# A change to a kernel

A Trainium2 kernel in Tile for eight cores. Each change is traced through the code before it is run; then its result is given, and at the end why.

## The inputs

From the reference program:

~~~python
kernel_name = 'mk_seq_preln_d1_jaxref_r4_7b0c52'
~~~

The reference program's inputs, by name, type and shape, before any split over the cores:

~~~text
L0_attn_x: bfloat16 [2, 2048, 256]
L0_attn_Wq: bfloat16 [256, 256]
L0_attn_Wk: bfloat16 [256, 256]
L0_attn_Wv: bfloat16 [256, 256]
L0_attn_Wb: bfloat16 [256, 4]
L0_attn_conv_q: bfloat16 [256, 1, 4]
L0_attn_conv_k: bfloat16 [256, 1, 4]
L0_attn_conv_v: bfloat16 [256, 1, 4]
L0_attn_g: bfloat16 [64]
L0_attn_Wo: bfloat16 [256, 256]
L0_ffn_centroids: bfloat16 [8, 256]
L0_ffn_routing_bias: bfloat16 [8]
L0_ffn_Wfc_r: bfloat16 [8, 1024, 256]
L0_ffn_Wproj_r: bfloat16 [8, 256, 1024]
L0_ffn_Wfc_sh: bfloat16 [2, 1024, 256]
L0_ffn_Wproj_sh: bfloat16 [2, 256, 1024]
~~~

## The kernel

This version passes the check below. Parts that the changes do not touch are left out, as marked.

~~~python
import numpy as np
import ml_dtypes
import concourse.bass as bass
from concourse import mybir
AF = mybir.ActivationFunctionType
ALU = mybir.AluOpType
AX = mybir.AxisListType
BF = mybir.dt.bfloat16
F32 = mybir.dt.float32
GROUPS = [list(range(8))]
def input_shard_spec():
    c8 = ("core_a", "core_b", "hbm")
    return {
        "L0_ffn_Wfc_r": (c8, None, None),
        "L0_ffn_Wproj_r": (c8, None, None),
        "L0_ffn_Wfc_sh": ("core_a", ("core_b", "hbm"), None),
        "L0_ffn_Wproj_sh": ("core_a", None, ("core_b", "hbm")),
    }
def _consts():
    i = np.arange(128)
    I, J = i[:, None], i[None, :]
    b64 = (I // 64) == (J // 64)
    c = {}
    c["ident"] = np.eye(128)
    c["head"] = b64.astype(float)
    c["ones"] = np.ones((128, 128))
    hi = float(np.float32(ml_dtypes.bfloat16(64e-5)))
    c["he_hi"] = b64 * hi
    c["he_lo"] = b64 * (64e-5 - hi)
    low = ((I // 64) == (J // 64)) & (J < I)
    m8 = ((I // 8) == (J // 8)) & (J < I)
    c["nl8"] = -(m8.astype(float))
    c["nu8"] = -(m8.T.astype(float))
    c["off8t"] = -((low & ((I // 16) == (J // 16)) & ((I // 8) != (J // 8))).T.astype(float))
    c["off16"] = -((low & ((I // 16) != (J // 16))).astype(float))
    c["idm2"] = -2 * np.eye(128)
    c["tri"] = (I < J).astype(float)
    c["sel4"] = np.stack([(i == r) for r in (0, 1, 64, 65)], 1).astype(float)
    c["chunk2"] = np.stack([(i // 64 == r) for r in (0, 1)], 1).astype(float)
    off = {}
    cols = []
    pos = 0
    for k, v in c.items():
        off[k] = (pos, v.shape[1])
        cols.append(v)
        pos += v.shape[1]
    return np.concatenate(cols, 1).astype(ml_dtypes.bfloat16), off
def _percore():
    t = np.zeros((8, 128, 48), np.float32)
    for r in range(8):
        b, s = r // 4, r % 4
        for q in range(8):
            m = 1.0 if (q // 4 == b and q < r) else 0.0
            t[r, :, 16 + q] = m if q else 0.0
            t[r, :, 24 + q] = m
            t[r, :, 32 + q] = (1.0 - m) if q else 0.0
        t[r, :, 8] = 1.0 if s > 0 else 0.0
        t[r, :, 40] = 1.0
        t[r, :, 41] = 1.0 if b == 1 else 0.0
        t[r, :, 42] = -3.0
    return t.reshape(8 * 128, 48)
def kernel(tc, ins, outs):
    nc = tc.nc
    x = ins["L0_attn_x"][:, :, :].flatten_outer_dims()
    cnp, coff = _consts()
    cdram = nc.inline_tensor(cnp, name="kconst")
    pdram = nc.inline_tensor(_percore(), name="kpercore")
    pid = nc.sync.partition_id()
    with (
        tc.sbuf_pool(name="sb", bufs=1) as sb,
        tc.psum_pool(name="ps", bufs=8) as pp,
    ):
        _n = [0]
        TAGS = {"ksq": "s1", "Ysb": "s1", "xn": "s2", "Pk": "s2", "diag": "s3", "lr0": "s3", "qkvT": "s4", "lr1": "s4"}
        KEEP = ("x", "pc", "cst", "x2", "xf", "xfT", "wgt", "acc", "ob", "g_sh", "g_fc0", "g_fc1", "g_pj0", "g_pj1")
        at_cm = tc.sbuf_pool(name="at", bufs=1)
        at = at_cm.__enter__()
        def T(shape, dt=BF, name="t"):
            _n[0] += 1
            return (sb if name in KEEP else at).tile(shape, dt, name=f"{name}_{_n[0]}", tag=TAGS.get(name, f"{name}_{_n[0]}"))
        def P(shape, dt=F32):
            _n[0] += 1
            return pp.tile(shape, dt, name=f"ps_{_n[0]}", tag="b")
        def H(shape, dt=F32):
            _n[0] += 1
            return pp.tile(shape, dt, name=f"ph_{_n[0]}", tag="b")
        E = mybir.EngineType
        ms = tc.manual_schedule(engines={E.PE, E.Activation, E.DVE, E.Pool})
        ms.__enter__()
        wsrc = T([128, 512], BF, "wsrc")
        nc.gpsimd.memset(wsrc[:], 0.0)
        mv = T([128, 5, 2], F32, "mv")
        nc.gpsimd.memset(mv[:], 1.0)
        eps = T([128, 1], F32, "eps")
        nc.gpsimd.memset(eps[:], 1e-5)
        z0 = T([128, 1], F32, "z0")
        nc.gpsimd.memset(z0[:], 0.0)
        x_sb = T([128, 4, 256], BF, "x")
        idt = T([128, 128], BF, "idt")
        cw_b = T([128, 3, 2, 4], BF, "cwb")
        wqkv = T([128, 3, 2, 256], BF, "wqkv")
        xh = T([3, 256], BF, "xh")
        pc = T([128, 48], F32, "pc")
        wb = T([128, 2, 4], BF, "wb")
        cst = T([128, cnp.shape[1]], BF, "cst")
        fs_n = T([128, 2, 256], BF, "fsn")
        ps_n = T([128, 2, 256], BF, "psn")
# ... lines 108 to 110 left out
        g_b = T([128, 1], BF, "gb")
        cent = T([8, 256], BF, "cent")
        rb_b = T([128, 8], BF, "rbb")
        def ld_cw(i, q):
            q.dma_start(out=cw_b[:, i], in_=ins["L0_attn_conv_" + "qkv"[i]][:, :, :].rearrange("(k p) o j -> p k (o j)", p=128))
        def ld_w(i, q):
            q.dma_start(out=wqkv[:, i], in_=ins["L0_attn_W" + "qkv"[i]][:, :].rearrange("(k p) c -> p k c", p=128))
        nc.scalar.dma_start(out=idt[:], in_=cdram[:, 0:128])
        ld_cw(1, nc.scalar)
        ld_w(1, nc.scalar)
        for hf in range(2):
            nc.sync.dma_start(out=x_sb[:, 2 * hf:2 * hf + 2],
                              in_=x[bass.ds(pid * 512 + 256 * hf, 256), :].rearrange("(t p) d -> p t d", p=128))
        nc.sync.dma_start(out=xh[:], in_=x[bass.ds((pid * 512 + 4093) % 4096, 3), :])
        ld_cw(2, nc.gpsimd)
        ld_cw(0, nc.gpsimd)
        ld_w(2, nc.sync)
        nc.sync.dma_start(out=pc[:], in_=pdram[:, :][bass.ds(pid * 128, 128), :])
        ld_w(0, nc.sync)
        nc.sync.dma_start(out=fs_n[:], in_=ins["L0_ffn_Wfc_sh"][0].rearrange("(t p) d -> p t d", p=128))
        nc.sync.dma_start(out=ps_n[:], in_=ins["L0_ffn_Wproj_sh"][0].rearrange("(t p) f -> p t f", p=128))
        nc.sync.dma_start(out=fr_n[:], in_=ins["L0_ffn_Wfc_r"][0].rearrange("(t p) d -> p t d", p=128))
        nc.sync.dma_start(out=cst[:, 128:], in_=cdram[:, 128:])
        nc.sync.dma_start(out=pr_n[:], in_=ins["L0_ffn_Wproj_r"][0].rearrange("(t p) f -> p t f", p=128))
        def C(k):
            o, w = coff[k]
            return cst[:, o:o + w]
        ident = idt[:]
        nc.scalar.preload_act_table_set("natural_log_exp_and_others")
        def warm(n, dep=None):
            wps = P([128, 512])
            for i in range(n):
                nc.tensor.matmul(wps[:], wsrc[:, 0:128], wsrc[:], start=True, stop=True)
        warm(16)
        def cp(eng, out, in_):
            if eng is nc.scalar:
                eng.copy(out, in_)
            else:
                eng.tensor_copy(out, in_)
        I32 = mybir.dt.int32
        def rsqrt(out, xin, n, np_=128, iters=2):
            y = T([128, n], F32, "nr_y")
# ... lines 153 to 155 left out
            V = nc.vector
            V.tensor_scalar(y.bitcast(I32), xin.bitcast(I32), 1, None, ALU.logical_shift_right)
            V.tensor_scalar(y.bitcast(I32), y.bitcast(I32), -1, 0x5F3759DF, ALU.mult, ALU.add)
            V.tensor_scalar(a, xin, -0.5, None, ALU.mult)
            for it in range(iters):
                V.tensor_tensor(t, y, y, ALU.mult)
                V.tensor_tensor(t, t, a, ALU.mult)
                V.scalar_tensor_tensor(out if it == iters - 1 else y, t, 1.5, y, ALU.add, ALU.mult)
        diag = T([128, 3, 2, 4, 128], BF, "diag")
        cw = T([128, 4], F32, "cw")
        nc.gpsimd.tensor_copy(cw[:], cw_b[:, 1, 0])
        for j in range(4):
            nc.scalar.activation(diag[:, 1, 0, j], ident, AF.Copy, scale=cw[:, j:j + 1])
        def diag_pool(i, ct):
            n = len(ct)
            nc.gpsimd.tensor_tensor(diag[:, i, ct[0]:ct[-1] + 1].rearrange("p a b c -> p (a b) c"),
                                    ident.unsqueeze(1).to_broadcast([128, 4 * n, 128]),
                                    cw_b[:, i, ct[0]:ct[-1] + 1].rearrange("p a b -> p (a b)").unsqueeze(2).to_broadcast([128, 4 * n, 128]),
                                    ALU.mult)
        diag_pool(1, (1,))
        diag_pool(2, (0, 1))
        diag_pool(0, (0, 1))
        nc.gpsimd.dma_start(out=wb[:], in_=ins["L0_attn_Wb"][:, :].rearrange("(k p) c -> p k c", p=128))
        nc.gpsimd.dma_start(out=wo_b[:], in_=ins["L0_attn_Wo"][:, :].rearrange("(k p) c -> p k c", p=128))
        for h in range(2):
            nc.gpsimd.dma_start(out=g_b[64 * h:64 * h + 64, :], in_=ins["L0_attn_g"][:].unsqueeze(1))
        nc.gpsimd.dma_start(out=cent[:], in_=ins["L0_ffn_centroids"][:, :])
        nc.gpsimd.dma_start(out=rb_b[:], in_=ins["L0_ffn_routing_bias"][:].partition_broadcast(128))
# ... lines 184 to 210 left out
        s_pj = T([128, 8, 256], BF, "s_pj")
        def w_sh(eng):
            pt = P([128, 2, 256], BF)
            for k in range(2):
                for f in range(2):
                    nc.tensor.transpose(pt[:, k, f * 128:f * 128 + 128], fs_n[:, f, k * 128:k * 128 + 128], ident)
            cp(eng, s_sh[:, 0], pt[:])
            pt = P([128, 2, 256], BF)
            for f in range(2):
                for k in range(2):
                    nc.tensor.transpose(pt[:, f, k * 128:k * 128 + 128], ps_n[:, k, f * 128:f * 128 + 128], ident)
            cp(eng, s_sh[:, 1], pt[:])
        def w_fc(k, eng):
            for h in range(2):
                pt = P([128, 4, 128], BF)
                for f in range(4):
                    nc.tensor.transpose(pt[:, f], fr_n[:, 4 * h + f, k * 128:k * 128 + 128], ident)
                cp(eng, s_fc[:, k, h * 512:h * 512 + 512], pt[:].rearrange("p f c -> p (f c)"))
        def w_pj(h, eng):
            pt = P([128, 2, 256], BF)
            for f in range(2):
                for k in range(2):
                    nc.tensor.transpose(pt[:, f, k * 128:k * 128 + 128], pr_n[:, k, (2 * h + f) * 128:(2 * h + f) * 128 + 128], ident)
            cp(eng, s_pj[:, 2 * h:2 * h + 2], pt[:])
        g_sh = T([128, 8, 1024], BF, "g_sh")
        g_fc = [T([128, 8, 1024], BF, "g_fc%d" % k) for k in range(2)]
        g_pj = [T([128, 8, 1024], BF, "g_pj%d" % k) for k in range(2)]
        bc_list = [(g_sh, s_sh[:].rearrange("p a b c -> p (a b c)")),
                   (g_fc[0], s_fc[:, 0]), (g_fc[1], s_fc[:, 1]),
                   (g_pj[0], s_pj[:, 0:4].rearrange("p a b -> p (a b)")),
                   (g_pj[1], s_pj[:, 4:8].rearrange("p a b -> p (a b)"))]
        def gather(dst, src):
            with tc.collective(replica_groups=GROUPS, shared_outs=[dst[:]], sems=1) as cc:
                (recv,) = cc.sems
                inc = cc.remote_dma_broadcast_einops(dst[:], src, remote_sem=recv, repeat="R p f -> S p R f")
                cc.wait_inc(recv, 16, acquire=[dst[:]])
# ... lines 247 to 277 left out
        beta = T([128, 16], F32, "beta")
        def h64(ap):
            return ap.rearrange("p t (h d) -> p (t h) d", h=4)
        def bc(ap, n):
            return ap.unsqueeze(2).to_broadcast([128, n, 64])
        def conv_tok(i, hf, dst):
            pk = P([128, 2, 256])
            for t2 in range(2):
                t = 2 * hf + t2
                for ct in range(2):
                    for j in range(4):
                        nc.tensor.matmul(pk[:, t2, ct * 128:ct * 128 + 128],
                                         qkvT[:, i, ct, t * 128 + j + 1:t * 128 + j + 129], diag[:, i, ct, j],
                                         start=(j == 0), stop=(j == 3))
            nc.scalar.activation(dst[:, 2 * hf:2 * hf + 2], pk[:], AF.Silu)
        for hf in (1, 0):
# ... lines 294 to 304 left out
        for hf in range(2):
# ... lines 306 to 327 left out
        gather(*bc_list[1])
        def H2():
            return H([128, 2, 128])
        def sq(name):
            return [T([128, 2, 128], BF, name + str(s)) for s in range(2)]
        L8, L8T, G, o8T, o16 = sq("L8"), sq("L8T"), sq("G"), sq("o8T"), sq("o16")
        AA = []
# ... lines 335 to 362 left out
        for s in range(2):
            nc.gpsimd.tensor_tensor(o16[s][:], AA[s][1][:], M2(C("off16")), ALU.mult)
        def mm(out, terms):
            for t in range(2):
                for n, (l, r) in enumerate(terms):
                    lt = l[:, t] if len(l.shape) == 3 else l
                    rt = r[:, t] if len(r.shape) == 3 else r
                    nc.tensor.matmul(out[:, t], lt, rt, start=(n == 0), stop=(n == len(terms) - 1))
        def stage(d1, t1, d2=None, t2=None):
            for s in range(2):
                p1 = H2()
# ... lines 374 to 389 left out
        Y, Q4T = sq("Y"), sq("Q4T")
        stage(Q4T, lambda s: [(P2[s][:], P2T[s][:]), (ident, ident)], Y, lambda s: [(P2T[s][:], G[s][:]), (ident, G[s][:])])
        X, XT = sq("X8"), sq("X8T")
        stage(X, lambda s: [(Q4T[s][:], Y[s][:])], XT, lambda s: [(Y[s][:], Q4T[s][:])])
        g32 = T([128, 1], F32, "g32")
        nc.vector.tensor_copy(g32[:], g_b[:])
        rb = T([128, 8], F32, "rb")
        nc.vector.tensor_copy(rb[:], rb_b[:])
        wo = T([128, 2, 256], BF, "wo")
        nc.vector.tensor_scalar(wo[:], wo_b[:], g32[:, 0:1], None, ALU.mult)
        Pm = sq("Pm")
        stage(Pm, lambda s: [(o8T[s][:], X[s][:])])
        D, DT = sq("D"), sq("DT")
        stage(DT, lambda s: [(Pm[s][:], XT[s][:]), (ident, XT[s][:])], D, lambda s: [(XT[s][:], Pm[s][:]), (ident, X[s][:])])
        N, NT = sq("N"), sq("NT")
        stage(N, lambda s: [(DT[s][:], o16[s][:])], NT, lambda s: [(o16[s][:], DT[s][:])])
        Q2T, Y2 = sq("Q2T"), sq("Y2")
        stage(Q2T, lambda s: [(N[s][:], NT[s][:]), (ident, ident)], Y2, lambda s: [(NT[s][:], D[s][:]), (ident, D[s][:])])
        Xf = sq("Xf")
        for s in range(2):
            p1 = H2()
            mm(p1, [(Q2T[s][:], Y2[s][:])])
            (nc.scalar.mul(Xf[s][:], p1[:], 3.0) if s == 0 else nc.vector.tensor_scalar(Xf[s][:], p1[:], 3.0, None, ALU.mult))
        Ysb = T([128, 4, 256], BF, "Ysb")
        Pk = T([128, 4, 256], BF, "Pk")
        Pv = T([128, 4, 256], BF, "Pv")
        pco = H([128, 2, 2, 8])
        pys = []
        for t in range(4):
            py = H([128, 256])
            nc.tensor.matmul(py[:], Xf[t // 2][:, t % 2], kn[:, t], start=True, stop=False)
            nc.tensor.matmul(py[:], C("idm2"), kn[:, t], start=False, stop=True)
            pys.append(py)
        for t in range(4):
            nc.scalar.copy(Ysb[:, t], pys[t][:])
            pv_eng = nc.gpsimd if t < 2 else nc.vector
            nc.vector.tensor_tensor(Pk[:, t], Ysb[:, t], kb[:, t], ALU.mult)
            pv_eng.tensor_tensor(Pv[:, t], Ysb[:, t], vb[:, t], ALU.mult)
        tc.keep_in_program_order(nc.scalar.preload_act_table_set("natural_log_exp_and_others"))
        for t in range(4):
            for ab, src in ((0, Pk), (1, Pv)):
                for ct in range(2):
                    nc.tensor.matmul(pco[:, ab, ct, 2 * t:2 * t + 2], src[:, t, ct * 128:ct * 128 + 128], C("chunk2"),
                                     start=True, stop=True)
        ca = T([128, 2, 8], F32, "ca")
        cb = T([128, 2, 8], F32, "cb")
        cAB = T([128, 2, 2, 9], F32, "cAB")
        cA, cB = cAB[:, 0], cAB[:, 1]
        zer = T([128, 8], F32, "zer")
        nc.gpsimd.memset(zer[:], 0.0)
        nc.gpsimd.memset(cA[:, :, 0:1], 1.0)
        nc.gpsimd.memset(cB[:, :, 0:1], 0.0)
        nc.vector.tensor_scalar(ca[:], pco[:, 0], -1.0, 1.0, ALU.mult, ALU.add)
        nc.vector.tensor_copy(cb[:], pco[:, 1])
        for ct in range(2):
            nc.vector.tensor_tensor_scan(cA[:, ct, 1:9], ca[:, ct], zer[:], 1.0, ALU.mult, ALU.add)
        for ct in range(2):
            nc.vector.tensor_tensor_scan(cB[:, ct, 1:9], ca[:, ct], cb[:, ct], 0.0, ALU.mult, ALU.add)
        exd = T([128, 8, 4], F32, "exd")
        with tc.collective(replica_groups=GROUPS, shared_outs=[exd[:]], sems=1) as cc:
            (recv,) = cc.sems
            inc = cc.remote_dma_broadcast_einops(exd[:], cAB[:].rearrange("p a c n -> p (a c) n")[:, :, 8], remote_sem=recv,
                                                 repeat="R p f -> S p R f")
            cc.wait_inc(recv, 16, acquire=[exd[:]])
        def spec(ap):
            return ap.rearrange("p k (n c) -> p k n c", c=64)[:, :, :, 0:2]
        pqs = H([128, 2, 16])
        for ct in range(2):
            nc.tensor.matmul(pqs[:, ct].rearrange("p (n c) -> p n c", c=2), C("head"),
                             qe[:, ct].rearrange("p (n c) -> p n c", c=64)[:, :, 0:2], start=True, stop=True)
        rqf = rq[:].rearrange("p k n c -> p (k n c)")
        nc.scalar.activation(rqf, pqs[:].rearrange("p k n -> p (k n)"), AF.Ln, bias=z0[:, 0:1], scale=1.0)
        nc.scalar.activation(rqf, rqf, AF.Exp, scale=-0.5)
        pvs = H([128, 2, 16])
        for ct in range(2):
            for t in range(4):
                nc.tensor.matmul(pvs[:, ct, 4 * t:4 * t + 4], vb[:, t, ct * 128:ct * 128 + 128], C("sel4"), start=True, stop=True)
        qn = T([128, 2, 8, 2], F32, "qn")
        nc.vector.tensor_tensor(qn[:], spec(qT[:]), rq[:], ALU.mult)
# ... lines 469 to 472 left out
        for ct in range(2):
            nc.tensor.matmul(pal[:], C("ones"), sp[:, ct].rearrange("p n c -> p (n c)"), start=(ct == 0), stop=(ct == 1))
        wu = T([128, 2, 2, 8, 2], F32, "wu")
        nc.vector.tensor_copy(wu[:, 0], spec(kbT[:]))
        nc.vector.tensor_copy(wu[:, 1], pvs[:].rearrange("p k (n c) -> p k n c", c=2))
        nc.vector.memset(spec(qe[:]), 1.0 / 64)
        al = T([128, 8, 3], F32, "al")
        nc.vector.tensor_tensor(al[:], pal[:].rearrange("p (n c) -> p n c", c=3), pc[:, 40:43].unsqueeze(1).to_broadcast([128, 8, 3]), ALU.mult)
        w4 = wu[:].rearrange("p i k n c -> p (i k) n c")
        tmp8 = T([128, 4, 8], F32, "tmp8")
        nc.vector.tensor_tensor(tmp8[:], w4[:, :, :, 0], al[:, :, 2].unsqueeze(1).to_broadcast([128, 4, 8]), ALU.mult)
        nc.vector.tensor_tensor(w4[:, :, :, 1], w4[:, :, :, 1], tmp8[:], ALU.add)
        for i in range(2):
            nc.vector.tensor_tensor(wu[:, i], wu[:, i], al[:, :, 0:2].unsqueeze(1).to_broadcast([128, 2, 8, 2]), ALU.mult)
        adds = wu[:, 1]
        nc.vector.tensor_tensor(spec(qT[:]), qn[:], wu[:, 0], ALU.subtract)
        w_fc(1, nc.scalar)
        gather(*bc_list[2])
        w_pj(0, nc.scalar)
        w_pj(1, nc.scalar)
        gather(*bc_list[3])
        w_pj(2, nc.scalar)
        w_pj(3, nc.scalar)
        gather(*bc_list[4])
        ev = exd[:].rearrange("p r (a c) -> p a c r", a=2)
        fAB = T([128, 2, 2, 8], F32, "fAB")
        for a in range(2):
            nc.vector.tensor_tensor(fAB[:, a], ev[:, a], pc[:, 16 + 8 * a:24 + 8 * a].unsqueeze(1).to_broadcast([128, 2, 8]), ALU.mult)
        nc.vector.tensor_tensor(fAB[:, 0], fAB[:, 0], pc[:, 32:40].unsqueeze(1).to_broadcast([128, 2, 8]), ALU.add)
        sS = T([128, 2, 8], F32, "sS")
        Sd = T([128, 2, 8], F32, "Sd")
        nc.vector.tensor_tensor_scan(sS[:].rearrange("p c r -> p (c r)"), fAB[:, 0].rearrange("p c r -> p (c r)"),
                                     fAB[:, 1].rearrange("p c r -> p (c r)"), 0.0, ALU.mult, ALU.add)
        for ct in range(2):
            nc.vector.scalar_tensor_tensor(Sd[:, ct], cA[:, ct, 0:8], sS[:, ct, 7:8], cB[:, ct, 0:8], ALU.mult, ALU.add)
        ou = [T([128, 2, 256], BF, "ou%d" % i) for i in range(2)]
        osq = [T([128, 2, 256], BF, "osq%d" % i) for i in range(2)]
        oh = [T([128, 2, 256], BF, "oh%d" % i) for i in range(2)]
        lr = [T([128, 2, 256], F32, "lr%d" % i) for i in range(2)]
        lb = [T([128, 2, 256], BF, "lb%d" % i) for i in range(2)]
        x2p = []
        st2 = T([128, 4, 6], F32, "st2")
        mv2 = T([128, 4, 2], F32, "mv2")
        ve2 = T([128, 4], F32, "ve2")
        rs2 = T([128, 4], F32, "rs2")
        for hf in range(2):
            n4 = slice(4 * hf, 4 * hf + 4)
            nc.vector.tensor_tensor(ou[hf][:].rearrange("p k (n c) -> p k n c", c=64),
                                    qT[:, :, 256 * hf:256 * hf + 256].rearrange("p k (n c) -> p k n c", c=64),
                                    Sd[:, :, n4].unsqueeze(3).to_broadcast([128, 2, 4, 64]), ALU.mult)
            so = ou[hf][:].rearrange("p k (n c) -> p k n c", c=64)[:, :, :, 0:2]
            nc.vector.tensor_tensor(so, so, adds[:, :, n4], ALU.add)
            nc.vector.tensor_tensor(osq[hf][:], ou[hf][:], ou[hf][:], ALU.mult)
        for hf in range(2):
            pss = P([128, 2, 256])
            nc.tensor.matmul(pss[:], C("he_hi"), qe[:, :, 256 * hf:256 * hf + 256], start=True, stop=False)
            nc.tensor.matmul(pss[:], C("he_lo"), qe[:, :, 256 * hf:256 * hf + 256], start=False, stop=False)
            nc.tensor.matmul(pss[:], C("head"), osq[hf][:], start=False, stop=True)
            nc.scalar.activation(lr[hf][:], pss[:], AF.Ln, bias=z0[:, 0:1], scale=1.0 / 64)
            nc.scalar.activation(lb[hf][:], lr[hf][:], AF.Exp, scale=-0.5)
            nc.vector.tensor_tensor(oh[hf][:], ou[hf][:], lb[hf][:], ALU.mult)
        for hf in range(2):
            pw = P([128, 2, 256])
            x2p.append(pw)
            for t2 in range(2):
                t = 2 * hf + t2
                nc.tensor.matmul(pw[:, t2], ident, x_sb[:, t], start=True, stop=False)
                for ct in range(2):
                    nc.tensor.matmul(pw[:, t2], oh[hf][:, ct, t2 * 128:t2 * 128 + 128], wo[:, ct], start=False, stop=(ct == 1))
            h2 = slice(2 * hf, 2 * hf + 2)
            for t in (2 * hf, 2 * hf + 1):
                nc.vector.bn_stats(st2[:, t], pw[:, t % 2])
                nc.vector.bn_aggr(mv2[:, t], st2[:, t])
            nc.scalar.activation(rs2[:, h2], mv2[:, h2, 1], AF.Ln, bias=eps[:, 0:1])
            nc.scalar.activation(rs2[:, h2], rs2[:, h2], AF.Exp, scale=-0.5)
        tc.keep_in_program_order(nc.scalar.preload_act_table_set("gelu_and_others"))
        xf = T([128, 4, 256], F32, "xf")
        xfb = T([128, 4, 256], BF, "xfb")
        xfl = T([128, 4, 256], BF, "xfl")
        xfT = T([128, 2, 512], BF, "xfT")
        xlT = T([128, 2, 512], BF, "xlT")
        pts = [H([128, 2, 128], BF) for t in range(4)]
        def xfb_t(t):
            nc.vector.tensor_scalar(xfb[:, t], x2p[t // 2][:, t % 2], mv2[:, t, 0:1], rs2[:, t:t + 1], ALU.subtract, ALU.mult)
            for k in range(2):
                nc.tensor.transpose(pts[t][:, k], xfb[:, t, k * 128:k * 128 + 128], ident)
        def xfT_t(t):
            nc.vector.tensor_copy(xfT[:, :, 128 * t:128 * t + 128], pts[t][:])
        xfb_t(0)
        xfb_t(1)
        xfT_t(0)
        xfb_t(2)
        xfT_t(1)
        xfb_t(3)
        xfT_t(2)
        xfT_t(3)
        acc = T([128, 4, 256], F32, "acc")
        for t in range(4):
            nc.vector.tensor_scalar(xf[:, t], x2p[t // 2][:, t % 2], mv2[:, t, 0:1], rs2[:, t:t + 1], ALU.subtract, ALU.mult)
            nc.gpsimd.tensor_tensor(xfl[:, t], xf[:, t], xfb[:, t], ALU.subtract)
        for hf in range(2):
            nc.vector.tensor_tensor(acc[:, 2 * hf:2 * hf + 2], x2p[hf][:], xf[:, 2 * hf:2 * hf + 2], ALU.add)
        for t in range(4):
            pt = H([128, 2, 128], BF)
            for k in range(2):
                nc.tensor.transpose(pt[:, k], xfl[:, t, k * 128:k * 128 + 128], ident)
            nc.vector.tensor_copy(xlT[:, :, 128 * t:128 * t + 128], pt[:])
        ms.__exit__(None, None, None)
        cT = T([128, 2, 8], BF, "cT")
        pt = H([128, 2, 8], BF)
        for k in range(2):
            nc.tensor.transpose(pt[:, k], cent[:, k * 128:k * 128 + 128], ident[0:8, 0:8])
        nc.vector.tensor_copy(cT[:], pt[:])
        pr = H([128, 4, 8])
        for t in range(4):
            for n, (a, k) in enumerate(((xfT, 0), (xfT, 1), (xlT, 0), (xlT, 1))):
                nc.tensor.matmul(pr[:, t], a[:, k, t * 128:t * 128 + 128], cT[:, k], start=(n == 0), stop=(n == 3))
        raw = T([128, 4, 8], F32, "raw")
        nc.vector.tensor_copy(raw[:], pr[:])
        bal = T([128, 4, 8], F32, "bal")
        nc.vector.tensor_tensor(bal[:], raw[:], rb[:].unsqueeze(1).to_broadcast([128, 4, 8]), ALU.add)
        mx = T([128, 4, 8], F32, "mx")
        for t in range(4):
            nc.vector.max(mx[:, t], bal[:, t])
        sel = T([128, 4, 8], F32, "sel")
        nc.vector.tensor_tensor(sel[:], bal[:], mx[:, :, 1:2].to_broadcast([128, 4, 8]), ALU.is_ge)
        sg = T([128, 4, 8], F32, "sg")
        nc.scalar.activation(sg[:], raw[:], AF.Tanh, scale=0.5)
        nc.vector.tensor_scalar(sg[:], sg[:], 0.5, 0.5, ALU.mult, ALU.add)
        sm = T([128, 4, 8], F32, "sm")
        nc.vector.tensor_tensor(sm[:], sg[:], sel[:], ALU.mult)
        smx = T([128, 4], F32, "smx")
        nc.vector.reduce_max(smx[:], sm[:], axis=AX.X)
        nc.vector.tensor_tensor(sm[:], sg[:], smx[:].unsqueeze(2).to_broadcast([128, 4, 8]), ALU.subtract)
        nc.scalar.activation(sm[:], sm[:], AF.Exp)
        nc.vector.tensor_tensor(sm[:], sm[:], sel[:], ALU.mult)
        ssum = T([128, 4], F32, "ssum")
        nc.vector.reduce_sum(ssum[:], sm[:], axis=AX.X)
        nc.vector.reciprocal(ssum[:], ssum[:])
        wgt = T([128, 4, 8], F32, "wgt")
        nc.vector.tensor_tensor(wgt[:], sm[:], ssum[:].unsqueeze(2).to_broadcast([128, 4, 8]), ALU.mult)
        at_cm.__exit__(None, None, None)
        wk_cm = tc.sbuf_pool(name="wk", bufs=2, reuse_waits="tile")
        wk = wk_cm.__enter__()
        def fc_w(e, k, f):
            if e < 8:
                return g_fc[k][:, e, f * 128:f * 128 + 128]
            r = (e - 8) * 4 + f // 2
            return g_sh[:, r, k * 256 + (f % 2) * 128:k * 256 + (f % 2) * 128 + 128]
        def pj_w(e, f):
            if e < 8:
                return g_pj[f // 4][:, e, (f % 4) * 256:(f % 4) * 256 + 256]
            r = (e - 8) * 4 + f // 2
            return g_sh[:, r, 512 + (f % 2) * 256:512 + (f % 2) * 256 + 256]
        for e in (8, 9, 0, 1, 2, 3, 4, 5, 6, 7):
            h = wk.tile([128, 8, 512], BF, name="h", tag="h")
            for f in range(8):
                p1 = P([128, 512])
                for k in range(2):
                    nc.tensor.matmul(p1[:], fc_w(e, k, f), xfT[:, k], start=(k == 0), stop=(k == 1))
                nc.scalar.activation(h[:, f], p1[:], AF.Gelu)
            for t in range(4):
                p2 = P([128, 256])
                for f in range(8):
                    nc.tensor.matmul(p2[:], h[:, f, t * 128:t * 128 + 128], pj_w(e, f), start=(f == 0), stop=(f == 7))
                if e >= 8:
                    nc.vector.tensor_tensor(acc[:, t], p2[:], acc[:, t], ALU.add)
                else:
                    nc.vector.scalar_tensor_tensor(acc[:, t], p2[:], wgt[:, t, e:e + 1], acc[:, t], ALU.mult, ALU.add)
        ob = T([128, 4, 256], BF, "ob")
        nc.vector.tensor_copy(ob[:], acc[:])
        of = wk.tile([128, 8, 1024], BF, name="of", tag="of", bufs=1)
        with tc.collective(replica_groups=GROUPS, shared_outs=[of[:]], sems=1) as cc:
            (recv,) = cc.sems
            cc.remote_dma_broadcast_einops(of[:], ob[:].rearrange("p t d -> p (t d)"), remote_sem=recv, repeat="R p f -> S p R f")
            cc.wait_inc(recv, 16, acquire=[of[:]])
        ofl = outs[0][:, :, :].flatten_outer_dims().rearrange("(r t p) d -> p r t d", r=8, p=128)
        nc.sync.dma_start(out=ofl, in_=of[:].rearrange("p r (t d) -> p r t d", t=4))
        wk_cm.__exit__(None, None, None)
~~~

## The check

Each version is built for the chip and then run in the instruction-level simulator with its race detector on. The run must end, and the outputs must be finite and agree with the reference within bounds. A version can fail by a data race, a semaphore race, a deadlock, NaN or inf, wrong values, a read of memory that it has not written, or a refusal by the build. The simulator fills memory that was never written with NaN and refuses most reads of bytes that still belong to an earlier tile. Tile gives a tile its slot at its first write; tiles of one tag take their slots in the order in which the code first writes them, while other ready work may be reordered; a deadlock over slots is found when the kernel is built.

## Change 1, to the kernel above

~~~diff
--- before.py
+++ after.py
@@ -35,6 +35,9 @@
     c["off16"] = -((low & ((I // 16) != (J // 16))).astype(float))
     c["idm2"] = -2 * np.eye(128)
     c["tri"] = (I < J).astype(float)
+    c["iota1"] = np.tile(np.arange(1, 129), (128, 1))
+    c["iota129"] = np.tile(np.arange(129, 257), (128, 1))
+    c["io8"] = np.tile(np.arange(8), (128, 4))
     c["sel4"] = np.stack([(i == r) for r in (0, 1, 64, 65)], 1).astype(float)
     c["chunk2"] = np.stack([(i // 64 == r) for r in (0, 1)], 1).astype(float)
     off = {}
@@ -72,7 +75,7 @@
     ):
         _n = [0]
         TAGS = {"ksq": "s1", "Ysb": "s1", "xn": "s2", "Pk": "s2", "diag": "s3", "lr0": "s3", "qkvT": "s4", "lr1": "s4"}
-        KEEP = ("x", "pc", "cst", "x2", "xf", "xfT", "wgt", "acc", "ob", "g_sh", "g_fc0", "g_fc1", "g_pj0", "g_pj1")
+        KEEP = ("x", "pc", "cst", "idt", "xf", "xfb", "xfT", "cent", "rb", "mv2", "rs2", "s_pj", "ob", "acc", "g_sh", "g_fc0", "g_fc1", "g_pj0", "g_pj1")
         at_cm = tc.sbuf_pool(name="at", bufs=1)
         at = at_cm.__enter__()
         def T(shape, dt=BF, name="t"):
@@ -493,7 +496,6 @@
         gather(*bc_list[3])
         w_pj(2, nc.scalar)
         w_pj(3, nc.scalar)
-        gather(*bc_list[4])
         ev = exd[:].rearrange("p r (a c) -> p a c r", a=2)
         fAB = T([128, 2, 2, 8], F32, "fAB")
         for a in range(2):
@@ -548,9 +550,7 @@
         tc.keep_in_program_order(nc.scalar.preload_act_table_set("gelu_and_others"))
         xf = T([128, 4, 256], F32, "xf")
         xfb = T([128, 4, 256], BF, "xfb")
-        xfl = T([128, 4, 256], BF, "xfl")
         xfT = T([128, 2, 512], BF, "xfT")
-        xlT = T([128, 2, 512], BF, "xlT")
         pts = [H([128, 2, 128], BF) for t in range(4)]
         def xfb_t(t):
             nc.vector.tensor_scalar(xfb[:, t], x2p[t // 2][:, t % 2], mv2[:, t, 0:1], rs2[:, t:t + 1], ALU.subtract, ALU.mult)
@@ -566,54 +566,12 @@
         xfb_t(3)
         xfT_t(2)
         xfT_t(3)
-        acc = T([128, 4, 256], F32, "acc")
-        for t in range(4):
-            nc.vector.tensor_scalar(xf[:, t], x2p[t // 2][:, t % 2], mv2[:, t, 0:1], rs2[:, t:t + 1], ALU.subtract, ALU.mult)
-            nc.gpsimd.tensor_tensor(xfl[:, t], xf[:, t], xfb[:, t], ALU.subtract)
-        for hf in range(2):
-            nc.vector.tensor_tensor(acc[:, 2 * hf:2 * hf + 2], x2p[hf][:], xf[:, 2 * hf:2 * hf + 2], ALU.add)
-        for t in range(4):
-            pt = H([128, 2, 128], BF)
-            for k in range(2):
-                nc.tensor.transpose(pt[:, k], xfl[:, t, k * 128:k * 128 + 128], ident)
-            nc.vector.tensor_copy(xlT[:, :, 128 * t:128 * t + 128], pt[:])
-        ms.__exit__(None, None, None)
-        cT = T([128, 2, 8], BF, "cT")
-        pt = H([128, 2, 8], BF)
-        for k in range(2):
-            nc.tensor.transpose(pt[:, k], cent[:, k * 128:k * 128 + 128], ident[0:8, 0:8])
-        nc.vector.tensor_copy(cT[:], pt[:])
-        pr = H([128, 4, 8])
-        for t in range(4):
-            for n, (a, k) in enumerate(((xfT, 0), (xfT, 1), (xlT, 0), (xlT, 1))):
-                nc.tensor.matmul(pr[:, t], a[:, k, t * 128:t * 128 + 128], cT[:, k], start=(n == 0), stop=(n == 3))
-        raw = T([128, 4, 8], F32, "raw")
-        nc.vector.tensor_copy(raw[:], pr[:])
-        bal = T([128, 4, 8], F32, "bal")
-        nc.vector.tensor_tensor(bal[:], raw[:], rb[:].unsqueeze(1).to_broadcast([128, 4, 8]), ALU.add)
-        mx = T([128, 4, 8], F32, "mx")
-        for t in range(4):
-            nc.vector.max(mx[:, t], bal[:, t])
-        sel = T([128, 4, 8], F32, "sel")
-        nc.vector.tensor_tensor(sel[:], bal[:], mx[:, :, 1:2].to_broadcast([128, 4, 8]), ALU.is_ge)
-        sg = T([128, 4, 8], F32, "sg")
-        nc.scalar.activation(sg[:], raw[:], AF.Tanh, scale=0.5)
-        nc.vector.tensor_scalar(sg[:], sg[:], 0.5, 0.5, ALU.mult, ALU.add)
-        sm = T([128, 4, 8], F32, "sm")
-        nc.vector.tensor_tensor(sm[:], sg[:], sel[:], ALU.mult)
-        smx = T([128, 4], F32, "smx")
-        nc.vector.reduce_max(smx[:], sm[:], axis=AX.X)
-        nc.vector.tensor_tensor(sm[:], sg[:], smx[:].unsqueeze(2).to_broadcast([128, 4, 8]), ALU.subtract)
-        nc.scalar.activation(sm[:], sm[:], AF.Exp)
-        nc.vector.tensor_tensor(sm[:], sm[:], sel[:], ALU.mult)
-        ssum = T([128, 4], F32, "ssum")
-        nc.vector.reduce_sum(ssum[:], sm[:], axis=AX.X)
-        nc.vector.reciprocal(ssum[:], ssum[:])
-        wgt = T([128, 4, 8], F32, "wgt")
-        nc.vector.tensor_tensor(wgt[:], sm[:], ssum[:].unsqueeze(2).to_broadcast([128, 4, 8]), ALU.mult)
         at_cm.__exit__(None, None, None)
-        wk_cm = tc.sbuf_pool(name="wk", bufs=2, reuse_waits="tile")
+        wk_cm = tc.sbuf_pool(name="wk", bufs=1, reuse_waits="tile")
         wk = wk_cm.__enter__()
+        def W(shape, dt=BF, name="w", tag=None):
+            _n[0] += 1
+            return wk.tile(shape, dt, name=f"{name}_{_n[0]}", tag=tag or f"{name}_{_n[0]}")
         def fc_w(e, k, f):
             if e < 8:
                 return g_fc[k][:, e, f * 128:f * 128 + 128]
@@ -624,24 +582,232 @@
                 return g_pj[f // 4][:, e, (f % 4) * 256:(f % 4) * 256 + 256]
             r = (e - 8) * 4 + f // 2
             return g_sh[:, r, 512 + (f % 2) * 256:512 + (f % 2) * 256 + 256]
-        for e in (8, 9, 0, 1, 2, 3, 4, 5, 6, 7):
-            h = wk.tile([128, 8, 512], BF, name="h", tag="h")
+        io8 = C("io8").rearrange("p (t e) -> p t e", t=4)
+        hs = [W([128, 8, 512], BF, "hs%d" % i) for i in range(2)]
+        def fc1_sh(i):
             for f in range(8):
                 p1 = P([128, 512])
                 for k in range(2):
-                    nc.tensor.matmul(p1[:], fc_w(e, k, f), xfT[:, k], start=(k == 0), stop=(k == 1))
-                nc.scalar.activation(h[:, f], p1[:], AF.Gelu)
+                    nc.tensor.matmul(p1[:], fc_w(8 + i, k, f), xfT[:, k], start=(k == 0), stop=(k == 1))
+                nc.scalar.activation(hs[i][:, f], p1[:], AF.Gelu)
+        ya = []
+        def fc2_sh(i, ts):
+            for t in ts:
+                if i == 0 and t % 2 == 0:
+                    ya.append(P([128, 2, 256]))
+                for f in range(8):
+                    nc.tensor.matmul(ya[t // 2][:, t % 2], hs[i][:, f, t * 128:t * 128 + 128], pj_w(8 + i, f),
+                                     start=(i == 0 and t % 2 == 0 and f == 0), stop=False)
+        V = nc.vector
+        xfl = W([128, 4, 256], BF, "xfl")
+        xlT = W([128, 2, 512], BF, "xlT")
+        cT = W([128, 2, 8], BF, "cT")
+        for t in range(4):
+            V.tensor_scalar(xf[:, t], x2p[t // 2][:, t % 2], mv2[:, t, 0:1], rs2[:, t:t + 1], ALU.subtract, ALU.mult)
+            V.tensor_tensor(xfl[:, t], xf[:, t], xfb[:, t], ALU.subtract)
+        acc = T([128, 4, 256], F32, "acc")
+        for hf in range(2):
+            V.tensor_tensor(acc[:, 2 * hf:2 * hf + 2], x2p[hf][:], xf[:, 2 * hf:2 * hf + 2], ALU.add)
+        fc1_sh(0)
+        pc8 = H([128, 2, 8], BF)
+        for k in range(2):
+            nc.tensor.transpose(pc8[:, k], cent[:, k * 128:k * 128 + 128], ident[0:8, 0:8])
+        V.tensor_copy(cT[:], pc8[:])
+        for t in range(4):
+            pt = H([128, 2, 128], BF)
+            for k in range(2):
+                nc.tensor.transpose(pt[:, k], xfl[:, t, k * 128:k * 128 + 128], ident)
+            V.tensor_copy(xlT[:, :, 128 * t:128 * t + 128], pt[:])
+        pr = H([128, 4, 8])
+        for t in range(4):
+            for n, (a, k) in enumerate(((xfT, 0), (xfT, 1), (xlT, 0), (xlT, 1))):
+                nc.tensor.matmul(pr[:, t], a[:, k, t * 128:t * 128 + 128], cT[:, k], start=(n == 0), stop=(n == 3))
+        raw = W([128, 4, 8], F32, "raw")
+        bal = W([128, 4, 8], F32, "bal")
+        mx = W([128, 4, 8], F32, "mx")
+        mi = W([128, 4, 8], mybir.dt.uint32, "mi")
+        V.tensor_tensor(bal[:], pr[:], rb[:].unsqueeze(1).to_broadcast([128, 4, 8]), ALU.add)
+        V.tensor_copy(raw[:], pr[:])
+        for t in range(4):
+            V.max(mx[:, t], bal[:, t])
+        for t in range(4):
+            V.max_index(mi[:, t], mx[:, t], bal[:, t])
+        oh2 = W([128, 2, 4, 8], F32, "oh2")
+        for j in range(2):
+            V.tensor_tensor(oh2[:, j], io8, mi[:, :, j:j + 1].to_broadcast([128, 4, 8]), ALU.is_equal)
+        sel = W([128, 4, 8], BF, "sel")
+        V.tensor_tensor(sel[:], oh2[:, 0], oh2[:, 1], ALU.add)
+        fc1_sh(1)
+        pk = H([128, 6, 8])
+        for t in range(4):
+            nc.tensor.matmul(pk[:, t], C("tri"), sel[:, t], start=True, stop=(t % 2 == 0))
+            if t % 2:
+                nc.tensor.matmul(pk[:, t], C("ones"), sel[:, t - 1], start=False, stop=True)
+        for hf in range(2):
+            for t2 in range(2):
+                nc.tensor.matmul(pk[:, 4 + hf], C("ones"), sel[:, 2 * hf + t2], start=(t2 == 0), stop=(t2 == 1))
+        rank = W([128, 4, 8], F32, "rank")
+        V.scalar_tensor_tensor(rank[:], pk[:, 0:4], 1.0, sel[:], ALU.add, ALU.mult)
+        cntf = W([1, 2, 8], F32, "cntf")
+        cmax = W([1, 8], F32, "cmax")
+        reg = W([1, 16], mybir.dt.int32, "reg")
+        V.tensor_copy(cntf[:], pk[0:1, 4:6])
+        V.tensor_tensor(cmax[:], cntf[:, 0], cntf[:, 1], ALU.max)
+        V.tensor_scalar(reg[:, 0:8], cmax[:], 128.0, 1.0, ALU.min, ALU.max)
+        V.reduce_max(reg[:, 8:9], cmax[:], axis=AX.X)
+        S1 = [W([128, 8, 128], BF, "S%d" % t) for t in range(4)]
+        SW = [W([128, 8, 128], BF, "SW%d" % t) for t in range(4)]
+        def onehot(out, t, io):
+            V.tensor_tensor(out, io.unsqueeze(1).to_broadcast([128, 8, 128]),
+                            rank[:, t].unsqueeze(2).to_broadcast([128, 8, 128]), ALU.is_equal)
+        onehot(S1[0][:], 0, C("iota1"))
+        onehot(S1[1][:], 1, C("iota1"))
+        ohr = W([128, 2, 4, 8], F32, "ohr")
+        sg = W([128, 2, 4], F32, "sg")
+        w2 = W([128, 2, 4], F32, "w2")
+        V.tensor_tensor(ohr[:], oh2[:], raw[:].unsqueeze(1).to_broadcast([128, 2, 4, 8]), ALU.mult)
+        V.reduce_sum(sg[:].rearrange("p j t -> p (j t)"), ohr[:].rearrange("p j t e -> p (j t) e"), axis=AX.X)
+        nc.scalar.activation(sg[:], sg[:], AF.Tanh, scale=0.5)
+        V.tensor_tensor(w2[:, 0], sg[:, 0], sg[:, 1], ALU.subtract)
+        nc.scalar.activation(w2[:, 0], w2[:, 0], AF.Tanh, scale=0.25)
+        V.tensor_scalar(w2[:, 1], w2[:, 0], -0.5, 0.5, ALU.mult, ALU.add)
+        V.tensor_scalar(w2[:, 0], w2[:, 0], 0.5, 0.5, ALU.mult, ALU.add)
+        V.tensor_tensor(ohr[:], oh2[:], w2[:].unsqueeze(3).to_broadcast([128, 2, 4, 8]), ALU.mult)
+        wt = W([128, 4, 8], F32, "wt")
+        V.tensor_tensor(wt[:], ohr[:, 0], ohr[:, 1], ALU.add)
+        def weigh(t):
+            nc.gpsimd.tensor_tensor(SW[t][:], S1[t][:], wt[:, t].unsqueeze(2).to_broadcast([128, 8, 128]), ALU.mult)
+        weigh(0)
+        weigh(1)
+        onehot(S1[2][:], 2, C("iota1"))
+        onehot(S1[3][:], 3, C("iota1"))
+        weigh(2)
+        weigh(3)
+        gather(*bc_list[4])
+        fc2_sh(0, range(4))
+        _, ns = nc.values_load_multi_w_load_instructions(reg[0:1, 0:8], engines=[E.PE, E.DVE, E.Activation],
+                                                         min_val=1, max_val=128)
+        RR = []
+        for eng, m in ((nc.tensor, 2), (nc.scalar, 4), (nc.vector, 4)):
+            rs_ = [eng.shape_register(i) for i in range(8)]
+            for g in range(2):
+                eng.move_shape(rs_[4 * g:4 * g + 4], [[(1, ns[4 * g + i]), (128, m)] for i in range(4)])
+            RR.append(rs_)
+        RP, RA, RV = RR
+        yT = [W([128, 4, 128], BF, "yT%d" % i) for i in range(2)]
+        for i in range(2):
+            nc.gpsimd.memset(yT[i][:], 0.0)
+        xgs, hes, Ps, ys, pys = {}, {}, {}, {}, {}
+        def fl(ap):
+            return ap.rearrange("p a b c -> p (a b) c")
+        def ex_gather(e, S):
+            pg = P([128, 2, 2, 128])
+            for hf in range(2):
+                for k in range(2):
+                    for t2 in range(2):
+                        t = 2 * hf + t2
+                        nc.tensor.matmul(pg[:, k, hf], xfb[:, t, k * 128:k * 128 + 128], S[t][:, e],
+                                         start=(t2 == 0), stop=(t2 == 1))
+            xgs[e] = W([128, 2, 2, 128], BF, "xg", tag="xg%d" % (e % 3))
+            nc.scalar.activation(fl(xgs[e][:]).shape_from_register(RA[e]), fl(pg[:]).shape_from_register(RA[e]), AF.Copy)
+        def ex_fc1(e):
+            hes[e] = W([128, 8, 2, 128], BF, "he", tag="he%d" % (e % 2))
+            for f2 in range(4):
+                p1 = P([128, 2, 2, 128])
+                for f in range(2):
+                    for k in range(2):
+                        nc.tensor.matmul(p1[:, f].shape_from_register(RP[e]), fc_w(e, k, 2 * f2 + f),
+                                         xgs[e][:, k].shape_from_register(RP[e]), start=(k == 0), stop=(k == 1))
+                nc.scalar.activation(fl(hes[e][:, 2 * f2:2 * f2 + 2]).shape_from_register(RA[e]),
+                                     fl(p1[:]).shape_from_register(RA[e]), AF.Gelu)
+        def ex_fc2(e):
+            p2 = P([128, 2, 2, 128])
+            for k in range(2):
+                for f in range(8):
+                    nc.tensor.matmul(p2[:, k].shape_from_register(RP[e]), pj_w(e, f)[:, k * 128:k * 128 + 128],
+                                     hes[e][:, f].shape_from_register(RP[e]), start=(f == 0), stop=(f == 7))
+            V.tensor_copy(yT[e % 2][:].shape_from_register(RV[e]), fl(p2[:]).shape_from_register(RV[e]))
+        def ex_P(e, S):
+            pp_ = P([128, 4, 128], BF)
             for t in range(4):
-                p2 = P([128, 256])
-                for f in range(8):
-                    nc.tensor.matmul(p2[:], h[:, f, t * 128:t * 128 + 128], pj_w(e, f), start=(f == 0), stop=(f == 7))
-                if e >= 8:
-                    nc.vector.tensor_tensor(acc[:, t], p2[:], acc[:, t], ALU.add)
-                else:
-                    nc.vector.scalar_tensor_tensor(acc[:, t], p2[:], wgt[:, t, e:e + 1], acc[:, t], ALU.mult, ALU.add)
+                nc.tensor.transpose(pp_[:, t], S[t][:, e], ident)
+            Ps[e] = W([128, 4, 128], BF, "P", tag="P%d" % (e % 4))
+            V.tensor_copy(Ps[e][:], pp_[:])
+        def ex_ytr(e):
+            py = P([128, 2, 256], BF)
+            for hf in range(2):
+                for k in range(2):
+                    nc.tensor.transpose(py[:, hf, k * 128:k * 128 + 128], yT[e % 2][:, 2 * k + hf], ident)
+            ys[e] = W([128, 2, 256], BF, "y", tag="y%d" % (e % 2))
+            nc.scalar.copy(ys[e][:], py[:])
+        def ex_scatter(e):
+            for t in range(4):
+                nc.tensor.matmul(ya[t // 2][:, t % 2], Ps[e][:, t], ys[e][:, t // 2], start=False, stop=(e == 7 and t % 2 == 1))
+        fc2_sh(1, range(0, 2))
+        ex_gather(0, S1)
+        ex_gather(1, S1)
+        fc2_sh(1, range(2, 4))
+        for e in range(10):
+            if 2 <= e:
+                ex_ytr(e - 2)
+            if e < 8:
+                ex_fc1(e)
+                ex_P(e, SW)
+            if 2 <= e:
+                ex_scatter(e - 2)
+            if 1 <= e <= 8:
+                ex_fc2(e - 1)
+            if e + 2 < 8:
+                ex_gather(e + 2, S1)
+        big = nc.values_load(reg[0:1, 8:9], min_val=0, max_val=256)
+        with tc.If(big > 128):
+            for t in range(4):
+                onehot(S1[t][:], t, C("iota129"))
+                V.tensor_tensor(SW[t][:], S1[t][:], wt[:, t].unsqueeze(2).to_broadcast([128, 8, 128]), ALU.mult)
+            yx = [P([128, 2, 256]) for hf in range(2)]
+            for e in range(8):
+                pg = P([128, 2, 2, 128])
+                for hf in range(2):
+                    for k in range(2):
+                        for t2 in range(2):
+                            t = 2 * hf + t2
+                            nc.tensor.matmul(pg[:, k, hf], xfb[:, t, k * 128:k * 128 + 128], S1[t][:, e],
+                                             start=(t2 == 0), stop=(t2 == 1))
+                xg = W([128, 2, 2, 128], BF, "xg", tag="xg0")
+                V.tensor_copy(xg[:], pg[:])
+                he = W([128, 8, 2, 128], BF, "he", tag="he0")
+                for f2 in range(4):
+                    p1 = P([128, 2, 2, 128])
+                    for f in range(2):
+                        for k in range(2):
+                            nc.tensor.matmul(p1[:, f], fc_w(e, k, 2 * f2 + f), xg[:, k], start=(k == 0), stop=(k == 1))
+                    nc.scalar.activation(he[:, 2 * f2:2 * f2 + 2], p1[:], AF.Gelu)
+                p2 = P([128, 2, 2, 128])
+                for k in range(2):
+                    for f in range(8):
+                        nc.tensor.matmul(p2[:, k], pj_w(e, f)[:, k * 128:k * 128 + 128], he[:, f], start=(f == 0), stop=(f == 7))
+                V.tensor_copy(yT[0][:], fl(p2[:]))
+                pp_ = P([128, 4, 128], BF)
+                for t in range(4):
+                    nc.tensor.transpose(pp_[:, t], SW[t][:, e], ident)
+                Pe = W([128, 4, 128], BF, "P", tag="P0")
+                V.tensor_copy(Pe[:], pp_[:])
+                py = P([128, 2, 256], BF)
+                for hf in range(2):
+                    for k in range(2):
+                        nc.tensor.transpose(py[:, hf, k * 128:k * 128 + 128], yT[0][:, 2 * k + hf], ident)
+                ye = W([128, 2, 256], BF, "y", tag="y0")
+                V.tensor_copy(ye[:], py[:])
+                for t in range(4):
+                    nc.tensor.matmul(yx[t // 2][:, t % 2], Pe[:, t], ye[:, t // 2], start=(e == 0 and t % 2 == 0),
+                                     stop=(e == 7 and t % 2 == 1))
+            for hf in range(2):
+                V.tensor_tensor(acc[:, 2 * hf:2 * hf + 2], yx[hf][:], acc[:, 2 * hf:2 * hf + 2], ALU.add)
         ob = T([128, 4, 256], BF, "ob")
-        nc.vector.tensor_copy(ob[:], acc[:])
-        of = wk.tile([128, 8, 1024], BF, name="of", tag="of", bufs=1)
+        for hf in range(2):
+            V.tensor_tensor(ob[:, 2 * hf:2 * hf + 2], ya[hf][:], acc[:, 2 * hf:2 * hf + 2], ALU.add)
+        ms.__exit__(None, None, None)
+        of = W([128, 8, 1024], BF, "of")
         with tc.collective(replica_groups=GROUPS, shared_outs=[of[:]], sems=1) as cc:
             (recv,) = cc.sems
             cc.remote_dma_broadcast_einops(of[:], ob[:].rearrange("p t d -> p (t d)"), remote_sem=recv, repeat="R p f -> S p R f")
~~~

### Trace

1. The hunks in order.
   - `_consts`: adds `iota1`, `iota129` and `io8` to `cst`.
   - `KEEP`: adds `idt`, `xfb`, `cent`, `rb`, `mv2`, `rs2`, `s_pj`; drops `x2`, `wgt`.
   - `gather(*bc_list[4])` leaves its old place and returns after `weigh(3)`.
   - `xfl`, `xlT`, `xf`, `acc` and the router are removed from before the exit of pool `at`.
   - `wk` has bufs=1, with helper `W`.
   - New code after it: router with ranks, one-hot matrices, shape registers, a pipeline over eight experts, an `If` for overflow, and a new `ob`.
   - `ms.__exit__` moves to after `ob`.

2. Constants. `iota129` holds 129 to 256. bfloat16 has 8 significant bits, so integers to 256 are exact. `io8` is `np.tile(np.arange(8), (128, 4))`, shape [128, 32], and `rearrange("p (t e) -> p t e", t=4)` fits. Columns are 11*128 + 256 + 32 + 4 + 2 = 1702, and `C(k)` finds offsets from the dictionary. All lie past column 128, which `cst[:, 128:]` loads.

3. Lifetimes. Which old names are read after `at_cm.__exit__`? They are `xf`, `xfb`, `xfT`, `mv2`, `rs2`, `rb`, `cent`, `ident` (`idt`), `cst`, `s_pj` through `bc_list[4]`, and the gathered `g_sh`, `g_fc0`, `g_fc1`, `g_pj0`, `g_pj1`. All are in `KEEP`. `xf` is created before and first written after, in pool `sb`. `x2p` is PSUM. `wgt` has no reader left. `g_pj1` is written by the moved gather, and its first reader is `pj_w(e, f)` with f ≥ 4 and e < 8, in `ex_fc2(0)`; `fc2_sh` uses `g_sh`. The gather comes earlier in the code, so Tile sees write then read.

4. Space. `sb`: the five gathered buffers take 80 KiB; `xf`, `acc`, `s_pj` 4 KiB each; `cst` 3.4; `x`, `xfb`, `xfT`, `ob` 2 each; about 104 KiB. `wk`: `hs` 16, `xfl` and `xlT` 4, `S1` and `SW` 16, `yT` 2, `xg` 3, `he` 8, `P` 4, `y` 2, `of` 16; about 71 KiB plus small tiles. The sum near 177 KiB is well under 208.

5. Router. `V.tensor_tensor(bal[:], pr[:], rb...)` has one PSUM input, which VectorE allows. `max` and `max_index` give the two top indices in `mi[:, :, 0:2]`, and `oh2[:, j]` compares them with `io8`. The weights: the old code is softmax over two sigmoids, so w0 = sigmoid(s0 - s1). With s = 0.5 + 0.5·tanh(raw/2), w0 = 0.5 + 0.5·tanh(0.25(t0 - t1)). The code has `scale=0.5`, then the difference, then `scale=0.25`, and w1 is formed from `w2[:, 0]` before that is overwritten. The formulas agree.

6. Ranks. `tri` is I < J, so `tri.T @ sel` counts earlier tokens in the tile. Odd t adds `ones` times `sel[:, t - 1]`. Flags: t=0 start and stop; t=1 start, then stop on the second. Each group in bank `pk` ends before the next `start` clears the bits, so no open sum is lost. `rank = (pk + 1) * sel` runs 1 to 256 per half and is 0 for unselected tokens, which matches no iota value. `pk[:, 4 + hf]` gives counts, and `reg` holds min(max, 128) clipped up to 1, with the unclipped maximum in column 8.

7. Bank bits of `ya`. Four token tiles share two banks while accumulating for long. Does a second start wipe a partial sum? `start=(i == 0 and t % 2 == 0 and f == 0)` sets one start per bank. At t=1, f=0 the columns have clear bits from that start and are overwritten, then added to. This is the idiom the Trainium skill's PSUM page gives for groups with disjoint columns. `fc2_sh(1)` and every `ex_scatter` have `start=False`. `yx` uses the same form with `e == 0`.

8. Partial widths. Could an unwritten column be read? For expert e with count n, `xgs[e]` is written as 4 runs of n; `ex_fc1` reads 2 runs of n per k; `p1` and `hes[e]` have n; `p2` has n. Only `yT` is read whole, in `ex_ytr`. `nc.gpsimd.memset(yT[i][:], 0.0)` comes before, so columns past n are zero or an older expert's finite values. Rows of `Ps[e]` for ranks above the count are zero, so they contribute 0. With count 0, n is 1 and S selects nothing, so `xg` is 0. In the `If`, all tiles are written in full.

9. Layout. `yT` index is 2k + hf, from `fl(p2)` with a=k, b=hf. `ex_ytr` transposes `yT[..][:, 2 * k + hf]` into `py[:, hf, k*128..]`, giving rank by 256. `Ps[e][:, t]` is rank by token, so the scatter yields token by 256. `ys[e][:, t // 2]` picks the right half. `pj_w(e, f)[:, k*128..]` as stationary gives d by rank. All consistent.

10. Slots of shared tags. Code order is program order on PE, ACT, DVE and Pool.
    - e=0: fc1(0), P(0), gather(2) into `xg2`.
    - e=1: fc1(1), P(1), fc2(0) into `yT[0]`, gather(3) into `xg0`, whose last reader was fc1(0).
    - e=2: ytr(0), fc1(2) into `he0`, last read by fc2(0) at e=1; scatter(0); fc2(1).
    - e=4: P(4) reuses `P0`, last read by scatter(0) at e=2. `y0` from ytr(2) follows scatter(0).
    - e=9: ytr(7), scatter(7) with the stops; no fc2, since e ≤ 8.
    - `yT[0]` is rewritten by fc2(2) at e=3 after ytr(0) at e=2.
    Every reuse follows its last reader, so no slot cycle appears.

11. PSUM. Eight banks with tag `b`. `x2p` holds two until the `acc` adds on DVE, which precede every later DVE copy. `fc1_sh(0)` can take the remaining slots as ACT drains them. Then `ya` holds two to the end and six rotate; `ex_fc1` needs four in turn, each drained by ACT. In the `If`, `yx` takes two more and four rotate. DVE waits for PE only on work earlier in code, so no in-order wait points forward.

12. Pool and collectives. `weigh` reads `S1` and `wt`, both SBUF. The gather sits on all cores at the same place and outside the `If`, so a core that skips the `If` still takes part. `yT` memsets after it wait at most for an operation that needs nothing later. The `If` holds no collective.

13. Registers. `values_load_multi_w_load_instructions` reads `reg` after its DVE writers; Tile orders it. Twenty-four shape registers, eight per engine, are set before use. Whether the builder has so many is not covered by the Trainium skill. `big` is at most 256, which matches `max_val=256`; the `If` covers ranks 129 to 256.

14. Numerics. Expert outputs and weights are now rounded to bfloat16 before the scatter. The old `h` and weights were bfloat16 already, so the added rounding is of the size of the output's own. `acc` still starts as `x2p` plus `xf`, and `ob = ya + acc` has one PSUM input.

15. Weighing. No fault emerged. The riskiest access is the whole read of `yT` by `ex_ytr` after a write of only n columns; `nc.gpsimd.memset(yT[i][:], 0.0)` closes it. The residual risk lies in shape registers and the `If` inside the manual schedule. Forecast: it should pass.

Verdict before the run: it passes the check (chance of passing: 76 in 100).

### Result

The version deadlocked.

~~~text
concourse.bass_interp.DeadlockException: Deadlock detected!
Tile ps_368_1898 (needed by I-1887, BassTileConditionalBlock from kernel.py::763) is waiting for a slot of tag 'b' of pool 'ps' (bufs=8); only 2 of that tag's slots are held (by ps_266_1110, ps_267_1127), but this control-flow block can't start until as many are free as its body uses.
If the tiles on a line above must be live at the same time, raise bufs= for their tag or give some of them another tag.
Core 0, ins I-2477, InstTensorTensor from kernel.py::808 deadlocked waiting for instruction I-2474, InstTensorTensor from kernel.py::805 to complete in instruction I-2477
Core 0, ins I-2477, InstTensorTensor from kernel.py::808 deadlocked waiting for instruction I-1887, BassTileConditionalBlock from kernel.py::763 to start in instruction I-2477
Core 0, ins I-2478, InstTensorTensor from kernel.py::808 deadlocked waiting for instruction I-2475, InstTensorTensor from kernel.py::805 to complete in instruction I-2478
Core 0, ins I-2478, InstTensorTensor from kernel.py::808 deadlocked waiting for instruction I-2477, InstTensorTensor from kernel.py::808 to start in instruction I-2478
Core 0, ins I-2483, InstRemoteDMABroadcastHostgenTriggerAnt from kernel.py::813 deadlocked waiting for instruction I-2478, InstTensorTensor from kernel.py::808 to complete in instruction I-2483
Core 0, ins I-2483, InstRemoteDMABroadcastHostgenTriggerAnt from kernel.py::813 deadlocked waiting for instruction I-2477, InstTensorTensor from kernel.py::808 to complete in instruction I-2483
Core 0, ins I-2484, InstRemoteWaitInc from kernel.py::814 deadlocked waiting for instruction I-2483, InstRemoteDMABroadcastHostgenTriggerAnt from kernel.py::813 to complete in instruction I-2484
Core 0, ins I-2485, InstDMACopy from kernel.py::816 deadlocked waiting for instruction I-2484, InstRemoteWaitInc from kernel.py::814 to complete in instruction I-2485
[cut]
~~~

## Trying a fix

The message names the `tc.If` block, I-1887, which needs slots of PSUM tag `b`. Two of its eight are held, by `ps_266_1110` and `ps_267_1127`; the block waits at its start for all that its body uses. The body names 66 such tiles: two for `yx` and eight for each of eight experts (`pg`, four `p1`, `p2`, `pp_`, `py`). Rotation lets them fill every slot. The two holders are likely the `ya` banks, whose last reader is the `ob` add, I-2477 and I-2478, after the block. Those adds wait for the block, and the block for them. The added `ob` line with `ya[hf][:]` sets this off. A repair must read `ya` for the last time before the `If`; `acc` already collects `yx` in float32, so it can take `ya` too. The message ends in a cut.

~~~diff
--- before.py
+++ after.py
@@ -760,4 +760,6 @@
             if e + 2 < 8:
                 ex_gather(e + 2, S1)
+        for hf in range(2):
+            V.tensor_tensor(acc[:, 2 * hf:2 * hf + 2], ya[hf][:], acc[:, 2 * hf:2 * hf + 2], ALU.add)
         big = nc.values_load(reg[0:1, 8:9], min_val=0, max_val=256)
         with tc.If(big > 128):
@@ -806,5 +808,5 @@
         ob = T([128, 4, 256], BF, "ob")
         for hf in range(2):
-            V.tensor_tensor(ob[:, 2 * hf:2 * hf + 2], ya[hf][:], acc[:, 2 * hf:2 * hf + 2], ALU.add)
+            V.tensor_copy(ob[:, 2 * hf:2 * hf + 2], acc[:, 2 * hf:2 * hf + 2])
         ms.__exit__(None, None, None)
         of = W([128, 8, 1024], BF, "of")
~~~

Both `ya` banks are released before the block, so all eight slots are free at its start and `ob` reads only SBUF. The tags `xg0`, `he0`, `P0` and `y0` have no live holder there either. The sum stays float32 and gains no tile. Inside the block `yx` holds two slots and six rotate in code order. The remaining risk is a fault in the shape registers or a race that the deadlock hid, which is moderate. Chance of passing: 80 in 100.

The patched version passed the check.

The run confirms that two `acc` adds ahead of `big`, with a plain copy into `ob`, end the deadlock; the patched version was not run on a chip. With `ya` released, the block's demand fits in eight slots, though no run prints it. The "must" in the try is too strict: by the message's rule, a body that used at most the six slots left would also have started with `ya` still held. The fault is cured and the overflow path kept. Given up is the single closing add: `ya` and `yx` now both pass through `acc`, and `ob` takes an extra step.

## Why change 1 failed

The deciding rule stands in the message: the block "can't start until as many are free as its body uses". Tile also schedules an `If` as one discrete unit, so a tile whose last read has to wait for the block cannot give up its slot while the block waits to start. The sum is 8 slots less the tiles live across the block. It left six, and the run with all eight free passed, so the demand is seven or eight.

Before the change this fault could not arise: the printed kernel has no control-flow block among its PSUM tiles, and every slot of tag `b` was recycled in straight code.

On a chip. The build stops while the instructions are being ordered, so no program exists and nothing reaches a chip.

The trace in hindsight. Step 11 went wrong: "In the `If`, `yx` takes two more and four rotate." It assumed that slots inside the block are recycled against outside holders as in straight code. Step 12 looked at the `If` only for collectives, and step 15 named it a residual risk without counting. The count to make was the block's demand against the slots left by `ya`, which is first written in `fc2_sh` and was read last in the `ob` adds after the block. That shape is printed, though the exact demand rule appears only in the message.

Step 14 is loose: the old routing weights `wgt` were `F32`, so rounding them to bfloat16 in `SW` is new; this has no part in the deadlock. Step 1 lists `xf` among what is removed before the exit of pool `at`; only its writes moved, and the tile is still created there, as step 3 says. The pass of the patched version also answers the doubt of steps 13 and 15: the twenty-four shape registers build. The totals of step 4 and the order of the groups in step 6 stand.

To carry over. When a Tile `If` body allocates from a tag that also has tiles live across the block which the body does not use, compare the slots the body uses over its whole length, not the fewest it could run with, with `bufs` minus those live tiles; do not count on rotation inside the block against the outside holders. Where the body names more tiles than `bufs`, that number is not the count: this body names 66 and starts when all eight slots are free.
